# A change to a kernel

A Trainium2 kernel in raw Bass for eight cores. Each change is traced through the code before it is run; then its result is given, and at the end why.

## The inputs

From the reference program:

~~~python
kernel_name = 'mk_prb_d1_jaxref_2048_04d058'
def setup_inputs(seed: int = 0):
    np.random.seed(seed)
    _w = jnp.asarray
    def _L0_attn_setup():
        import jax, jax.numpy as jnp
        import numpy as np
        B, T, HID = (1, 2048, 2048)
        H = 16
        D = HID // H
        EPS = 1e-05
        def _layer_norm(x, eps=1e-05):
            mu = jnp.mean(x, axis=-1, keepdims=True)
            var = jnp.mean((x - mu) ** 2, axis=-1, keepdims=True)
            return (x - mu) * jax.lax.rsqrt(var + eps)
        def _feature_map(x, gamma, beta):
            return _layer_norm(x * gamma + beta)
        key = jax.random.key(seed)
        ks = jax.random.split(key, 8)
        s = HID ** (-0.5)
        return {'hidden_states': jax.random.normal(ks[0], (B, T, HID), jnp.float32), 'Wq': jax.random.normal(ks[1], (HID, HID), jnp.float32) * s, 'Wk': jax.random.normal(ks[2], (HID, HID), jnp.float32) * s, 'Wv': jax.random.normal(ks[3], (HID, HID), jnp.float32) * s, 'Wo': jax.random.normal(ks[4], (HID, HID), jnp.float32) * s, 'gamma': 1.0 + 0.1 * jax.random.normal(ks[5], (D,), jnp.float32), 'beta': 0.1 * jax.random.normal(ks[6], (D,), jnp.float32)}
    _L0_attn_in = _L0_attn_setup()
    def _L0_ffn_setup():
        import jax, jax.numpy as jnp
        import numpy as np
        HIDDEN = 2048
        INTER = 5632
        EPS = 1e-05
        def rms_norm(x, g):
            var = jnp.mean(x * x, axis=-1, keepdims=True)
            return x * jax.lax.rsqrt(var + EPS) * g
        def activation_quant(x):
            scale = 127.0 / jnp.clip(jnp.max(jnp.abs(x), axis=-1, keepdims=True), 1e-05, None)
            return jnp.clip(jnp.round(x * scale), -128, 127) / scale
        def weight_quant(w):
            scale = 1.0 / jnp.clip(jnp.mean(jnp.abs(w)), 1e-05, None)
            return jnp.clip(jnp.round(w * scale), -1, 1) / scale
        def ste(x, q):
            return x + jax.lax.stop_gradient(q - x)
        def bit_linear(x, w, g):
            xn = rms_norm(x, g)
            xq = ste(xn, activation_quant(xn))
            wq = ste(w, weight_quant(w))
            return xq @ wq.T
        key = jax.random.key(seed)
        k1, k2, k3 = jax.random.split(key, 3)
        x = jax.random.normal(k1, (4, 2048, HIDDEN), dtype=jnp.float32)
        gate_w = jax.random.normal(k2, (2 * INTER, HIDDEN), dtype=jnp.float32) * HIDDEN ** (-0.5)
        down_w = jax.random.normal(k3, (HIDDEN, INTER), dtype=jnp.float32) * INTER ** (-0.5)
        gate_norm_w = jnp.ones((HIDDEN,), dtype=jnp.float32)
        down_norm_w = jnp.ones((INTER,), dtype=jnp.float32)
        return {'x': x, 'gate_w': gate_w, 'down_w': down_w, 'gate_norm_w': gate_norm_w, 'down_norm_w': down_norm_w}
    _L0_ffn_in = _L0_ffn_setup()
    _d = {
        "L0_attn_hidden_states": _L0_attn_in["hidden_states"],
        "L0_attn_Wq": _L0_attn_in["Wq"],
        "L0_attn_Wk": _L0_attn_in["Wk"],
        "L0_attn_Wv": _L0_attn_in["Wv"],
        "L0_attn_Wo": _L0_attn_in["Wo"],
        "L0_attn_gamma": _L0_attn_in["gamma"],
        "L0_attn_beta": _L0_attn_in["beta"],
        "L0_ffn_gate_w": _L0_ffn_in["gate_w"],
        "L0_ffn_down_w": _L0_ffn_in["down_w"],
        "L0_ffn_gate_norm_w": _L0_ffn_in["gate_norm_w"],
        "L0_ffn_down_norm_w": _L0_ffn_in["down_norm_w"],
    }
    _x0 = _d["L0_attn_hidden_states"]
    _d["L0_attn_hidden_states"] = jax.random.normal(jax.random.fold_in(jax.random.key(seed), 1), (2, 4096, 2048), dtype=_x0.dtype)
    del _x0
    return _d
~~~

## The kernel

This version passes the check below. Parts that the changes do not touch are left out, as marked.

~~~python
import numpy as np
import ml_dtypes
from contextlib import ExitStack
import concourse.bass as bass
import concourse.mybir as mybir
from concourse.bass_utils import run_bass_kernel_spmd
F32 = mybir.dt.float32
BF16 = mybir.dt.bfloat16
I8 = mybir.dt.int8
AX = mybir.AxisListType
ALU = mybir.AluOpType
ACT = mybir.ActivationFunctionType
T = 4096
DM = 2048
H = 16
HD = 128
INTER = 5632
G2 = 2 * INTER
NT = 32
NOWN = 8
NG = 8
NB = H * NG
EPS = 1e-5
EPS_BF = float(np.float32(EPS).astype(ml_dtypes.bfloat16))
ZEPS = EPS * EPS * HD
CR = 12582912.0
NFI = INTER // 128
NPAIR = INTER // 512
VD = 130
N_GW = DM * G2
N_DW = INTER * DM
class Count:
    def __init__(self, h):
        self.h = h
        self.n = 0
    def did(self, ins, k=1):
        ins.then_inc(self.h, k)
        self.n += k
        return self.n
class Table:
    def __init__(self, known):
        self.known = known
        self.found = {}
    def __setitem__(self, key, n):
        self.found[key] = n
    def __getitem__(self, key):
        return self.known[key] if self.known else 1
def build_nc(known=None):
    nc = bass.Bass("TRN2", target_bir_lowering=False)
    at = Table(known)
    def din(name, shape, dt=F32):
        return nc.dram_tensor(name, shape, dt, kind="ExternalInput").ap()
    def dtmp(name, shape, dt=BF16):
        return nc.dram_tensor(name, shape, dt, kind="Internal").ap()
# ... lines 55 to 69 left out
    outd = nc.dram_tensor("outd", [NOWN * 128, DM], F32, kind="ExternalOutput").ap()
    vsc = dtmp("vsc", [H, 128, NT, VD])
    osc = dtmp("osc", [H, 128, NOWN * 128])
# ... lines 73 to 76 left out
    E = es.enter_context
    def sem(name):
        return Count(E(nc.semaphore(name)))
# ... lines 80 to 92 left out
    s_ow = sem("s_ow")
    s_osb = sem("s_osb")
    s_wo = [sem("s_wo0"), sem("s_wo1")]
    s_gw = [sem(f"s_gw{i}") for i in range(4)]
    s_xq = sem("s_xq")
# ... lines 98 to 105 left out
    def sb(name, cols, dt=F32, at_=None, side=None, parts=128):
        kw = {"side": side} if side else {}
        return (at_ or es).enter_context(nc.sbuf_tensor(name, [parts, cols], dt, **kw))
    def ps(name, at_, dt=F32):
        return at_.enter_context(nc.psum_tensor(name, [128, 512 if dt == F32 else 1024], dt))
# ... lines 111 to 123 left out
    thp = sb("thp", 2)
    thm = sb("thm", 2)
    rs_g = sb("rs_g", 8)
    rsg2 = sb("rsg2", 8)
# ... lines 128 to 145 left out
    wfp = [sb(f"wfp{i}", 1024) for i in range(2)]
# ... lines 147 to 168 left out
    sgn = [sb(f"sgn{i}", 1024, BF16, es_t, "right") for i in range(4)]
# ... lines 170 to 191 left out
    tern = [[sb("terng0", 16 * 512, BF16, es_g), sb("ternu0", 16 * 512, BF16, es_g)]]
    xqT = sb("xqT", NOWN * DM, BF16, es_g)
    dnw_s = sb("dnw_s", INTER, F32, es_g)
    silu = [sb(f"silu{i}", 512, F32, es_g) for i in range(2)]
# ... lines 196 to 199 left out
    O_sb = sb("O_sb", H * NOWN * 128, BF16, es_g)
# ... lines 201 to 206 left out
    gps = [ps(f"gps{i}", es_pg) for i in range(3)]
    ups = [ps(f"ups{i}", es_pg) for i in range(3)]
# ... lines 209 to 244 left out
    V_STORES = [(t // 4, b) for kind, t, b in [(i + (0,))[:3] for i in P1] if kind == "V" and t % 4 == 3]
    V_STORES += [(j, b) for b in (2, 3) for j in range(NG)]
    P1B = [(t, b) for b in (2, 3) for t in range(NT)]
    DEV_AT = {c: s for s, c in enumerate(range(5, 56, 7))}
    XQ_AT = {c: s for s, c in enumerate(range(9, 60, 7))}
    def width(n, half):
        return (4 * half + 4 - max(n % NG, 4 * half)) * 128
    def steps(n):
        return [(half, slot) for half in (0, 1) if n % NG < 4 * half + 4 for slot in range(4)]
    def diag(n, half):
        return half == (n % NG) // 4
    TH_BLOCK = 14 * NG + 1
    LAG = 3
    NS2 = 6
    SEQ = [("v", 0, 0, 0)]
    SHARE = {}
    LASTX, VX, UX = {}, {0: 0}, {}
    for n in range(NB):
        st = steps(n)
        for i, (half, slot) in enumerate(st):
# ... lines 265 to 271 left out
            if i == 4 and n == TH_BLOCK:
                SEQ.append(("t", n, 0, 0))
    def jobs_of(n):
        h, j = divmod(n, NG)
        got = [("k", n + 2, 0)] if n + 2 < NB else []
        if j >= 6 and h + 1 < H:
            got.append(("q", h + 1, j - 6))
        return got
    JOBS = [("k", 0, 0), ("q", 0, 0), ("q", 0, 1), ("k", 1, 0)]
    for n in range(NB):
        JOBS += jobs_of(n)
    JOB = {key: c for c, key in enumerate(JOBS)}
    O_TILES = [(0, 1, 2), (3, 4, 5), (6, 7)]
    O_LAST = {2: 0, 5: 1, 7: 2}
    def o_at(c):
        return c // 3, (c % 3) * VD
    N_G, N_D = 176, 88
# ... lines 289 to 298 left out
    N_S = N_1 + 64
    ABS_V = {}
# ... lines 301 to 305 left out
    NPAIRS = 8 * NPAIR
    PAIRS_AT = {}
# ... lines 308 to 311 left out
    NCH = NPAIR * NOWN
    CH_AT = {it: [c for c in range(NCH) if 2 + c // 3 == it] for it in range(4 * NOWN + 1)}
    NDT = 4 * (NFI // 2)
    DT_AT = {q: [q + 6] if q + 6 < NDT else [] for q in range(NDT)}
    DT_AT[0] = [4, 5, 6]
    DOWN_ORDER = {m: [1, 3, 5, 7, 0, 2, 4, 6] if m < 3 else list(range(NOWN)) for m in range(4)}
    DT_LAST = 4
    def barrier(eng, n):
        eng.sem_inc(bar.h, 1)
        eng.wait_ge(bar.h, 5 * n)
    def sync_program(sp):
# ... lines 323 to 325 left out
        def load_abs(a):
            if a >= N_S + 4:
                sp.wait_ge(dve.h, at["abs", a - 4])
            else:
                sp.wait_ge(act.h, at["abs", N_S - 1])
            k = (a - N_S) % 4
            at["abs_in", a] = s_abs[k].did(sp.dma_start(
                out=wfp[k][:], in_=gwt_r[:, a * 1024:(a + 1) * 1024]), 16)
# ... lines 334 to 347 left out
        def load_w(q):
            h, i = divmod(q, 4)
            src = wk_r if i < 2 else wq_r
            if q >= 2:
                sp.wait_ge(dve.h, at["fold", q - 2])
            at["wst", q] = s_wst[q % 2].did(sp.dma_start(
                out=wst[q % 2][:], in_=src[:, h * DM + (i % 2) * 1024:h * DM + (i % 2 + 1) * 1024]), 16)
        def store_xq(s):
            sp.wait_ge(act.h, at["xq_s", s])
            at["xqw0", s] = s_xqw[0].did(sp.dma_start(out=xqsc[s][:, 0:8, :], in_=xqst[0]), 16)
            sp.wait_ge(dve.h, at["xq_v", s])
            at["xqw", s] = s_xqw[1].did(sp.dma_start(out=xqsc[s][:, 8:16, :], in_=xqst[1]), 16)
# ... lines 360 to 373 left out
        def load_v(n):
            h, j = divmod(n, NG)
            if n >= 4:
                sp.wait_ge(pe.h, at["v_free", n - 4])
            at["v", n] = s_v[n % 4].did(sp.dma_start(out=vt[n % 4][:], in_=vsc[h, :, 4 * j:4 * j + 4, :]), 16)
        def store_o(h):
            sp.wait_ge(dve.h, at["ot_out", h])
            at["ow", h] = s_ow.did(sp.dma_start(out=osc[h], in_=oT[:]), 16)
        for n in range(3):
            load_v(n)
        load_w(4)
        load_w(5)
        for a in range(N_S, N_S + 4):
            load_abs(a)
        for n in range(NB):
            h, j = divmod(n, NG)
            for a in ABS_V.get(n - 1, ()):
                if a + 4 < N_G:
                    load_abs(a + 4)
            if n + 3 < NB:
                load_v(n + 3)
            if j < 4 and 4 * (h + 1) + j + 2 < 4 * H:
                load_w(4 * (h + 1) + j + 2)
            if j == 3 and h:
                store_o(h - 1)
            if n == 15 * NG + 2:
                sp.wait_ge(pe.h, at["job", JOB["k", 15 * NG + 3, 0]])
                for s in range(NOWN):
                    at["xq"] = s_xq.did(sp.dma_start(out=xqT[:, s * DM:(s + 1) * DM], in_=xqsc[s]), 16)
            if n == 15 * NG + 4:
                sp.wait_ge(pe.h, at["job", JOB["k", 15 * NG + 5, 0]])
                at["dnw"] = s_dnw.did(sp.dma_start(out=dnw_s[:], in_=dnwin), 16)
        store_o(H - 1)
        def store_h(it):
            g, s = divmod(it, NOWN)
            sp.wait_ge(dve.h, at["hg", it])
            at["hgw", it] = s_hgw[it % 4].did(sp.dma_start(
                out=hgscr[s][:, g * 512:(g + 1) * 512], in_=hgb[it % 4][:]), 16)
        sp.wait_ge(s_ow.h, s_ow.n)
        sp.wait_ge(pe.h, at["p2_mm"])
        sp.wait_ge(act.h, at["act_p2"])
        at["osb"] = s_osb.did(sp.dma_start(
            out=O_sb.ap().rearrange("p (h c) -> p h c", h=H), in_=osc.rearrange("h p c -> p h c")), 16)
        def load_abs_d(it):
            if it >= 2:
                sp.wait_ge(act.h, at["abs_d", it - 2])
            at["abs_in_d", it] = s_absD[it % 2].did(sp.dma_start(
                out=wfx[it % 2][:], in_=dwt_r[:, it * 1024:(it + 1) * 1024]), 16)
        load_abs_d(0)
        load_abs_d(1)
        for it in range(NCH):
            store_h(it)
            if it + 2 < NCH:
                load_abs_d(it + 2)
        for k in range(4):
            sp.wait_ge(s_hgw[k].h, s_hgw[k].n)
        def load_h(c):
            jc, s = divmod(c, NOWN)
            if c >= 6:
                sp.wait_ge(dve.h, at["hq", c - 6])
            at["hgr", c] = s_hgr[c % 6].did(sp.dma_start(
                out=hgr[c % 6][:], in_=hgscr[s][:, jc * 512:(jc + 1) * 512]), 16)
        def store_a(it):
            m, s = divmod(it, NOWN)
            if it % 2:
                sp.wait_ge(dve.h, at["wo_out", it])
            else:
                sp.wait_ge(act.h, at["wo_out", it])
            at["aw", it] = s_aw[it % 3].did(sp.dma_start(
                out=asc[s][:, m * 512:(m + 1) * 512], in_=atb[it % 3][:]), 16)
        sp.wait_ge(dve.h, at["hmax", NCH - 1])
        sp.wait_ge(act.h, at["abs_d", NCH - 1])
        for c in range(6):
            load_h(c)
        for it in range(4 * NOWN):
            if it:
                store_a(it - 1)
            for c in CH_AT[it + 1]:
                if c + 6 < NCH:
                    load_h(c + 6)
        store_a(4 * NOWN - 1)
# ... lines 455 to 457 left out
        def load_addends(m):
            for s in range(NOWN):
                if m:
                    sp.wait_ge(dve.h, at["xa_free", m - 1, s])
                s_xo[m % 2].did(sp.dma_start(
                    out=xob[s][:], in_=xown[s * 128:(s + 1) * 128, m * 512:(m + 1) * 512]), 16)
                at["xo", m] = s_xo[m % 2].did(sp.dma_start(
                    out=atr[s][:], in_=asc[s][:, m * 512:(m + 1) * 512]), 16)
# ... lines 466 to 475 left out
    def pool_program(po):
        def load_wv(m, free):
            if free is not None:
                po.wait_ge(pe.h, at[free])
            for f4 in range(4):
                at["wv", m, f4] = s_wv[m % 2][f4].did(po.dma_start(
                    out=wvb[m % 2][:, f4 * 2048:(f4 + 1) * 2048],
                    in_=wv_r[:, m * 8192 + f4 * 2048:m * 8192 + (f4 + 1) * 2048]), 16)
        load_wv(0, None)
        po.wait_ge(s_x[1].h, at["x", 1])
        load_wv(1, None)
        load_wv(2, ("v_mm", NT - 1, 0))
        load_wv(3, ("v_mm", NT - 1, 1))
        for s in range(1, NOWN):
            po.wait_ge(dve.h, at["xqb", s - 1])
            at["x", NT + s] = s_xw.did(po.dma_start(out=xf[0][:], in_=xown[s * 128:(s + 1) * 128, :]), 16)
        def load_pair(p):
            for u in range(2):
                i = 2 * p + u
                if i >= 4 and u == 0:
                    po.wait_ge(act.h, at["tern_read", i - 4])
                elif i >= 4:
                    po.wait_ge(dve.h, at["tern_read", i - 4])
                at["tern_in", i] = s_gw[i % 4].did(po.dma_start(
                    out=wfp[i % 4][:], in_=gwt_r[:, i * 1024:(i + 1) * 1024]), 16)
        po.wait_ge(s_misc.h, at["misc"])
        for x, (kind, n, half, slot) in enumerate(SEQ):
            if kind == "s" and diag(n, half):
                u = UX[x]
                po.wait_ge(act.h, at["s_read", x])
                at["mask", u] = pool.did(po.tensor_tensor(
                    s2[u % NS2][:, 0:128], s2[u % NS2][:, 0:128], maskb[:, slot * 128:(slot + 1) * 128], ALU.mult))
            if n == 14 * NG + 6 and x == LASTX[n]:
                for k in range(2):
# ... lines 510 to 515 left out
        def load_wo(m):
            if m < 2:
                po.wait_ge(pe.h, at["up", (NPAIR - 1) * NOWN - 1])
            else:
                po.wait_ge(pe.h, at["wo_free", m - 2])
            at["wo", m] = s_wo[m % 2].did(
                po.dma_start(out=wosb[m % 2][:], in_=wot_r[:, m * 8192:(m + 1) * 8192]), 16)
        def load_down(q):
            i = 2 * NPAIRS + q
            if q % 2 == 0:
                po.wait_ge(act.h, at["tern_read", i - 4])
            else:
                po.wait_ge(dve.h, at["tern_read", i - 4])
            at["tern_in", i] = s_gw[i % 4].did(po.dma_start(
                out=wfp[i % 4][:], in_=dwt_r[:, q * 1024:(q + 1) * 1024]), 16)
# ... lines 531 to 538 left out
    def tensor_program(te):
# ... lines 540 to 542 left out
        def transpose_tile(t):
            te.wait_ge(dve.h, at["ln", t])
            for b in range(2):
                if t:
                    if b == 0:
                        te.wait_ge(act.h, at["tp", t - 1, 0])
                    else:
                        te.wait_ge(dve.h, at["tp", t - 1, 1])
                for f in range(8):
                    ins = te.transpose(tp_ps[b][:, f * 128:(f + 1) * 128],
                                       xnb[t % 2][:, (b * 8 + f) * 128:(b * 8 + f + 1) * 128], ident[:])
                at["tp_mm", t, b] = pe.did(ins)
        def transpose_xq(s):
            te.wait_ge(dve.h, at["xqb", s])
            for b in range(2):
                if b == 0:
                    te.wait_ge(act.h, at["xq_s", s - 1] if s else at["tp", NT - 1, 0])
                else:
                    te.wait_ge(dve.h, at["xq_v", s - 1] if s else at["tp", NT - 1, 1])
                for f in range(8):
                    ins = te.transpose(tp_ps[b][:, f * 128:(f + 1) * 128],
                                       xnb[0][:, (b * 8 + f) * 128:(b * 8 + f + 1) * 128], ident[:])
                at["xq_mm", s, b] = pe.did(ins)
# ... lines 566 to 584 left out
        for c, (t, b) in enumerate(P1B):
            values(t, b)
            if c in XQ_AT:
                transpose_xq(XQ_AT[c])
        def project(key, lo, hi):
            kind, a, half = key
            c = JOB[key]
            h, j = divmod(a, NG) if kind == "k" else (a, 0)
            for f in range(lo, hi):
                if f == 0:
                    te.wait_ge(dve.h, at["w", kind, h])
                    if c >= 2:
                        te.wait_ge(dve.h, at["job_out", c - 2])
                    else:
                        te.wait_ge(act.h, at["v_copy", 127])
                        te.wait_ge(act.h, at["xq_s", NOWN - 1])
                        te.wait_ge(dve.h, at["xq_v", NOWN - 1])
                if kind == "k":
                    ins = te.matmul(j_ps[c % 2][:], wkf[h % 2][:, f * 128:(f + 1) * 128],
                                    xv[:, j, f, :], start=(f == 0), stop=(f == 15))
                else:
                    ins = te.matmul(j_ps[c % 2][:], wqf[:, f * 128:(f + 1) * 128],
                                    xv[:, 4 * half:4 * half + 4, f, 0:128], start=(f == 0), stop=(f == 15))
                if f == 15:
                    at["job", c] = pe.did(ins)
# ... lines 610 to 629 left out
        def output(x):
            kind, n, half, slot = SEQ[x]
            if kind != "s":
                return
            h, j = divmod(n, NG)
            u, w = UX[x], width(n, half)
            te.wait_ge(act.h, at["s_read", x])
            te.wait_ge(s_v[n % 4].h, at["v", n])
            if j == 0 and slot == 0:
                start_outputs(h, half)
            tiles = list(range(4 * half + 4 - w // 128, 4 * half + 4))
            if diag(n, half):
                tiles = tiles[1:] + tiles[:1]
            for c in tiles:
                if c == j:
                    te.wait_ge(pool.h, at["mask", u])
                bank, col = o_at(c)
                lo = w - (4 * half + 4 - c) * 128
                ins = te.matmul(o_ps[bank][:, col:col + HD + 1], s2[u % NS2][:, lo:lo + 128],
                                vt[n % 4][:, slot * VD:slot * VD + HD + 1], start=False, stop=(c == j and slot == 3 and j in O_LAST))
            at["o", u] = pe.did(ins)
            if half == 1 and slot == 3:
                at["v_free", n] = pe.n
            if slot == 3 and j in O_LAST and diag(n, half):
                at["z", h, O_LAST[j]] = pe.n
        def start_outputs(h, half):
            te.wait_ge(dve.h, at["qsq", h, half])
            for c in range(4 * half, 4 * half + 4):
                bank, col = o_at(c)
                if c % 3 == 0 and h:
                    te.wait_ge(dve.h, at["O", h - 1, bank])
                te.matmul(o_ps[bank][:, col:col + HD + 1], qsq[h % 2][:, c * 128:(c + 1) * 128],
                          eps_bf[:, 0:HD + 1], start=(c % 3 == 0), stop=False)
        def transpose_o(h):
            te.wait_ge(dve.h, at["O", h, 2])
            if h:
                te.wait_ge(dve.h, at["ot_out", h - 1])
            for c in range(NOWN):
                ins = te.transpose(ot_ps[:, c * 128:(c + 1) * 128], oq[:, c * 128:(c + 1) * 128], ident[:])
            at["ot", h] = pe.did(ins)
        for key in JOBS[0:4]:
            project(key, 0, 16)
        for x in range(len(SEQ)):
            score(x)
            if x in SHARE:
                n, (i, of) = SEQ[x][1], SHARE[x]
                jobs = jobs_of(n)
                lo, hi = 16 * len(jobs) * i // of, 16 * len(jobs) * (i + 1) // of
                for q, key in enumerate(jobs):
                    project(key, max(0, min(16, lo - 16 * q)), max(0, min(16, hi - 16 * q)))
            if x >= LAG:
                output(x - LAG)
            if x in SHARE and n % NG == 1 and i == 0 and n > NG:
                transpose_o(n // NG - 1)
        for x in range(len(SEQ) - LAG, len(SEQ)):
            output(x)
        at["p2_mm"] = pe.n
        te.wait_ge(s_xq.h, at["xq"])
        te.wait_ge(act.h, at["s_read", len(SEQ) - 1])
        te.wait_ge(dve.h, at["job_out", len(JOBS) - 1])
        te.wait_ge(dve.h, at["O", H - 1, 0])
        te.wait_ge(dve.h, at["O", H - 1, 1])
        for it in range(NCH):
            g, s = divmod(it, NOWN)
            b, r = it % 3, g % 2
            if it >= 3:
                te.wait_ge(act.h, at["silu", it - 3])
            for f in range(16):
                if s == 0 and f % 2 == 0:
                    te.wait_ge(dve.h, at["tern", 8 * g + f // 2, 0])
                ins = te.matmul(gps[b][:], xqT[:, s * DM + f * 128:s * DM + (f + 1) * 128],
                                tern[r][0][:, f * 512:(f + 1) * 512], start=(f == 0), stop=(f == 15))
            at["gate", it] = pe.did(ins)
            if it == 0:
                transpose_o(H - 1)
            if it >= 3:
                te.wait_ge(dve.h, at["h", it - 3])
            for f in range(16):
                if s == 0 and f % 2 == 0:
                    te.wait_ge(dve.h, at["tern", 8 * g + f // 2, 1])
                ins = te.matmul(ups[b][:], xqT[:, s * DM + f * 128:s * DM + (f + 1) * 128],
                                tern[r][1][:, f * 512:(f + 1) * 512], start=(f == 0), stop=(f == 15))
            at["up", it] = pe.did(ins)
        te.wait_ge(s_osb.h, at["osb"])
        te.wait_ge(dve.h, at["ot_out", H - 1])
        for it in range(4 * NOWN):
            m, s = divmod(it, NOWN)
            if s == 0:
                te.wait_ge(s_wo[m % 2].h, at["wo", m])
            if it >= 2 and it % 2 == 0:
                te.wait_ge(act.h, at["wo_out", it - 2])
            elif it >= 2:
                te.wait_ge(dve.h, at["wo_out", it - 2])
            for hc in range(16):
                ins = te.matmul(wops[it % 2][:], O_sb[:, hc * 1024 + s * 128:hc * 1024 + (s + 1) * 128],
                                wosb[m % 2][:, hc * 512:(hc + 1) * 512], start=(hc == 0), stop=(hc == 15))
            at["wo_mm", it] = pe.did(ins)
# ... lines 727 to 739 left out
        te.wait_ge(dve.h, at["wo_out", 4 * NOWN - 1])
        te.wait_ge(act.h, at["silu", NCH - 1])
        te.wait_ge(dve.h, at["h", NCH - 1])
        def down_tile(q, s):
            m, f2 = divmod(q, NFI // 2)
            for k in range(2):
                f = 2 * f2 + k
                ins = te.matmul(d_ps[s][:], hqT[:, s * INTER + f * 128:s * INTER + (f + 1) * 128],
                                dtern[q % 8][:, k * 512:(k + 1) * 512], start=(f == 0), stop=(f == NFI - 1))
            return ins
        for q in range(NDT - DT_LAST):
            m, f2 = divmod(q, NFI // 2)
            te.wait_ge(dve.h, at["dtern", q])
            for s in range(NOWN):
                if q == 0 and s == 0:
                    te.wait_ge(dve.h, at["hqT", NCH - 1])
                elif f2 == 0 and m and s % 2 == 0:
                    te.wait_ge(act.h, at["d_out", m - 1, s])
# ... lines 758 to 771 left out
    def vector_program(v):
        def own():
            if dve.n:
                v.wait_ge(dve.h, dve.n)
        did = dve.did
# ... lines 777 to 785 left out
        def scalar1(out, in_, c, op):
            own()
            return did(v.tensor_single_scalar(out, in_, c, op))
        def statistics(i):
            buf = xf[i % 2] if i < NT else xf[0]
            if i <= NT:
                v.wait_ge(s_x[i % 2].h, at["x", i])
            else:
                v.wait_ge(s_xw.h, at["x", i])
            own()
            for c in range(4):
                did(v.bn_stats(bst[:, c * 6:(c + 1) * 6], buf[:, c * 512:(c + 1) * 512]))
            own()
            at["ln_var", i] = did(v.bn_aggr(lnst[:, 0:2], bst[:]))
        def layernorm(t):
            statistics(t)
            v.wait_ge(act.h, at["ln_s", t])
            own()
            did(v.reciprocal(lnst[:, 3:4], lnst[:, 2:3]))
            if t >= 2:
                v.wait_ge(pe.h, at["tp_mm", t - 2, 1])
            own()
            at["ln", t] = did(v.tensor_scalar(xnb[t % 2][:], xf[t % 2][:], lnst[:, 0:1], lnst[:, 3:4],
                                              ALU.subtract, ALU.mult))
        def xq_out(s):
            v.wait_ge(pe.h, at["xq_mm", s, 1])
            if s:
                v.wait_ge(s_xqw[1].h, at["xqw", s - 1])
            own()
            at["xq_v", s] = did(v.tensor_copy(xqst[1], tp_ps[1][:]))
# ... lines 816 to 839 left out
        def fold(q):
# ... lines 841 to 849 left out
            if i < 2 and h >= 2:
                v.wait_ge(pe.h, at["job", JOB["k", NG * (h - 2) + NG - 1, 0]])
            elif i >= 2 and h >= 1:
                v.wait_ge(pe.h, at["job", JOB["q", h - 1, 1]])
            own()
            at["fold", q] = did(v.tensor_tensor(
                dst[:, (i % 2) * 8:(i % 2 + 1) * 8, :], buf,
                wmean.ap().unsqueeze(2).to_broadcast([128, 8, HD]), ALU.subtract))
            at["w", "k" if i < 2 else "q", h] = dve.n
        def projected(c):
            kind, a, half = JOBS[c]
            v.wait_ge(pe.h, at["job", c])
            if kind == "k":
                n = a
                if n >= 3:
                    v.wait_ge(pe.h, at["s", LASTX[n - 3]])
                own()
                at["job_out", c] = at["k", n] = did(v.tensor_single_scalar(
                    kT[n % 3][:], j_ps[c % 2][:], betc[:, 0:1], ALU.add))
                if n >= 2:
                    v.wait_ge(pe.h, at["s", VX[n - 2]])
                own()
                at["ksq", n] = did(v.tensor_tensor(ksq[n % 2][:], kT[n % 3][:], kT[n % 3][:], ALU.mult))
            else:
                h, cols = a, slice(half * 512, (half + 1) * 512)
                if h >= 2:
                    v.wait_ge(pe.h, at["s", LASTX[NG * (h - 1) - 1]])
                    v.wait_ge(pe.h, at["z", h - 2, 2])
                own()
                at["job_out", c] = at["q", h, half] = did(v.tensor_single_scalar(
                    qT[h % 2][:, cols], j_ps[c % 2][:], betc[:, 0:1], ALU.add))
                own()
                at["qsq", h, half] = did(v.scalar_tensor_tensor(
                    qsq[h % 2][:, cols], qT[h % 2][:, cols], EPS / EPS_BF, qT[h % 2][:, cols], ALU.mult, ALU.mult))
        def absolute(a):
            v.wait_ge(s_abs[(a - N_S) % 4].h, at["abs_in", a])
            own()
            at["abs", a] = did(v.reduce_sum(wabs_g[:, a:a + 1], wfp[(a - N_S) % 4][:], axis=AX.X,
                                            apply_absolute_value=True))
        def normalise(h, bank):
            k, c0 = len(O_TILES[bank]), O_TILES[bank][0]
            o = o_ps[bank][:, 0:k * VD].rearrange("p (c d) -> p c d", d=VD)
            r = st1[:, c0:c0 + k]
            v.wait_ge(pe.h, at["z", h, bank])
            own()
            did(v.tensor_single_scalar(r.rearrange("p (c d) -> p c d", d=1), o[:, :, HD:HD + 1], ZEPS, ALU.add))
            own()
            did(v.reciprocal(r, r))
            if h and bank == 0:
                v.wait_ge(pe.h, at["ot", h - 1])
            own()
            at["O", h, bank] = did(v.tensor_tensor(
                oq[:, c0 * 128:(c0 + k) * 128].rearrange("p (c d) -> p c d", d=128), o[:, :, 0:HD],
                r.unsqueeze(2).to_broadcast([128, k, HD]), ALU.mult))
        def turned(h):
            v.wait_ge(pe.h, at["ot", h])
            if h:
                v.wait_ge(s_ow.h, at["ow", h - 1])
            own()
            at["ot_out", h] = did(v.tensor_copy(oT[:], ot_ps[:]))
# ... lines 910 to 937 left out
        def threshold_parts():
            v.wait_ge(act.h, at["act_abs"])
            own()
            at["th_part"] = did(v.reduce_sum(wabs_s[:, 0:1], wabs_g[:], axis=AX.X))
        def threshold(k, n_el):
            th = thp[:, k:k + 1]
            scalar1(th, wsum[:, k:k + 1], 1.0 / n_el, ALU.mult)
            scalar1(th, th, EPS, ALU.max)
            scalar1(th, th, 0.5, ALU.mult)
            at["th", k] = scalar1(thm[:, k:k + 1], th, -1.0, ALU.mult)
        def thresholds():
            v.wait_ge(act.h, at["wsum"])
            threshold(0, N_GW)
            at["rsg2"] = scalar1(rsg2[:], rs_g[:], thp[:, 0:1], ALU.mult)
            scalar1(rsg2u[:], rsg2[:], -2.0, ALU.mult)
        def gate_up_pair(p):
            g, f2 = divmod(p, 8)
            cols = slice(f2 * 1024, (f2 + 1) * 1024)
            w = wfp[(2 * p + 1) % 4]
            v.wait_ge(s_gw[(2 * p + 1) % 4].h, at["tern_in", 2 * p + 1])
            if p >= 16 and f2 == 0:
                v.wait_ge(pe.h, at["up", (g - 2) * NOWN + NOWN - 1])
            elif p == 0:
                v.wait_ge(pe.h, at["job", JOB["q", H - 1, 1]])
                v.wait_ge(pe.h, at["job", JOB["k", 15 * NG + 1, 0]])
            own()
            did(v.tensor_single_scalar(sgn[2][:], w[:], thp[:, 0:1], ALU.is_ge))
            own()
            at["tern_read", 2 * p + 1] = at["tern", p, 1] = did(v.scalar_tensor_tensor(
                tern[g % 2][1][:, cols], w[:], thm[:, 0:1], sgn[2][:], ALU.is_le, ALU.subtract))
            v.wait_ge(act.h, at["sign", 2 * p])
            own()
            at["tern_add", 2 * p] = at["tern", p, 0] = did(v.tensor_add(
                tern[g % 2][0][:, cols], sgn[0][:], sgn[1][:]))
        for n in range(NB):
            h, j = divmod(n, NG)
            if j < 4 and h + 1 < H:
                fold(4 * (h + 1) + j)
            if j == 0 and h:
                normalise(h - 1, 2)
# ... lines 978 to 980 left out
                normalise(h, 0)
            if j == 7:
                normalise(h, 1)
            for a in ABS_V.get(n, ()):
                absolute(a)
            if n == TH_BLOCK - 1:
                threshold_parts()
            if n == TH_BLOCK + 1:
                thresholds()
            if h == H - 1:
                gate_up_pair(j)
            for key in jobs_of(n):
                projected(JOB[key])
        normalise(H - 1, 2)
        v.wait_ge(s_dnw.h, at["dnw"])
        for it in range(NCH):
            g, s = divmod(it, NOWN)
            if it == 1:
                turned(H - 1)
            for p in PAIRS_AT[it]:
                gate_up_pair(p)
            v.wait_ge(act.h, at["silu", it])
            v.wait_ge(pe.h, at["up", it])
            if it >= 2:
                v.wait_ge(act.h, at["h_sq", it - 2])
            own()
            at["h", it] = did(v.scalar_tensor_tensor(hh[it % 2][:], ups[it % 3][:], rsg2u[:, s:s + 1],
                                                     silu[it % 2][:], ALU.mult, ALU.mult))
            if it >= 4:
                v.wait_ge(s_hgw[it % 4].h, at["hgw", it - 4])
            own()
            at["hg", it] = did(v.tensor_tensor(hgb[it % 4][:], hh[it % 2][:], dnw_s[:, g * 512:(g + 1) * 512],
                                               ALU.mult))
            own()
            at["hmax", it] = did(v.reduce_max(mxh[:, s * NPAIR + g:s * NPAIR + g + 1], hgb[it % 4][:], axis=AX.X,
                             apply_absolute_value=True))
        v.wait_ge(act.h, at["h_sq", NCH - 1])
        own()
        did(v.reduce_sum(st1[:, 0:8].rearrange("p (s o) -> p s o", o=1),
                         ssqh.ap().rearrange("p (s g) -> p s g", s=NOWN), axis=AX.X))
        did(v.reduce_max(st2[:, 0:8].rearrange("p (s o) -> p s o", o=1),
                         mxh.ap().rearrange("p (s g) -> p s g", s=NOWN), axis=AX.X))
        at["h_ms"] = scalar1(st1[:, 0:8], st1[:, 0:8], 1.0 / INTER, ALU.mult)
        v.wait_ge(act.h, at["h_rt"])
        own()
        did(v.reciprocal(st1[:, 0:8], st1[:, 8:16]))
        own()
        did(v.tensor_tensor(st2[:, 0:8], st2[:, 0:8], st1[:, 0:8], ALU.mult))
        scalar1(st2[:, 0:8], st2[:, 0:8], EPS, ALU.max)
        own()
# ... lines 1031 to 1034 left out
        scalar1(rsd2[:], st2[:, 0:8], 1.0 / 127.0, ALU.mult)
        v.wait_ge(act.h, at["abs_d", NCH - 1])
        own()
        at["th_part_d"] = did(v.reduce_sum(wabs_s[:, 1:2], wabs_d[:], axis=AX.X))
        def down_chunk(q):
# ... lines 1040 to 1049 left out
            w = wfp[i % 4]
            v.wait_ge(s_gw[i % 4].h, at["tern_in", i])
            own()
            did(v.tensor_scalar(sgn[2][:], w[:], thp[:, 1:2], 2.0, ALU.is_ge, ALU.mult))
            at["tern_read", i] = did(v.tensor_scalar(sgn[3][:], w[:], thm[:, 1:2], 2.0, ALU.is_le, ALU.mult))
            own()
            at["dtern", q] = did(v.tensor_sub(dtern[q % 8][:], sgn[2][:], sgn[3][:]))
        for it in range(4 * NOWN):
# ... lines 1058 to 1103 left out
    def scalar_program(sc):
        def own():
            if act.n:
                sc.wait_ge(act.h, act.n)
        did = act.did
        sc.wait_ge(dve.h, at["memset"])
        xv = xnT.ap().rearrange("p (j f c) -> p j f c", j=NG, f=16)
        def deviation(t):
            sc.wait_ge(dve.h, at["ln_var", t])
            at["ln_s", t] = did(sc.activation(lnst[:, 2:3], lnst[:, 1:2], ACT.Sqrt, bias=EPS))
        def deviation_rms(s):
            sc.wait_ge(dve.h, at["ln_var", NT + s])
            at["ln_s", NT + s] = did(sc.activation(lnst[:, 2:3], lnst[:, 1:2], ACT.Sqrt, bias=EPS * EPS,
                                                   scale=1.0 + EPS))
# ... lines 1118 to 1134 left out
        def load_abs(a):
            at["abs_in", a] = s_absS[a % 2].did(sc.dma_start(
                out=wfp[a % 2][:], in_=gwt_r[:, a * 1024:(a + 1) * 1024]), 16)
        def absolute(a):
            sc.wait_ge(s_absS[a % 2].h, at["abs_in", a])
            at["abs", a] = did(sc.activation(wfp[a % 2][:], wfp[a % 2][:], ACT.Abs,
                                             accum_out=wabs_g[:, a:a + 1]))
            if a + 2 < N_S:
                own()
                load_abs(a + 2)
        deviation(0)
        deviation(1)
        for i, item in enumerate(P1):
# ... lines 1148 to 1150 left out
            if item[0] == "T":
                t = item[1]
                sc.wait_ge(pe.h, at["tp_mm", t, 0])
                at["tp", t, 0] = did(sc.copy(
                    xv[:, t // 4, 0:8, (t % 4) * 128:(t % 4 + 1) * 128],
                    tp_ps[0].ap().rearrange("p (f c) -> p f c", f=8)))
                if t + 2 < NT:
                    deviation(t + 2)
# ... lines 1159 to 1170 left out
                s = XQ_AT[c]
                sc.wait_ge(pe.h, at["xq_mm", s, 0])
                if s:
                    sc.wait_ge(s_xqw[0].h, at["xqw0", s - 1])
                at["xq_s", s] = did(sc.copy(xqst[0], tp_ps[0][:]))
        def signs(i, k):
            w = wfp[i % 4]
            sc.wait_ge(s_gw[i % 4].h, at["tern_in", i])
            sc.wait_ge(dve.h, at["th", k])
            if i >= 2:
                sc.wait_ge(dve.h, at["tern_add", i - 2])
            did(sc.activation(sgn[0][:], w[:], ACT.Sign, bias=thm[:, k:k + 1]))
            at["tern_read", i] = at["sign", i] = did(sc.activation(sgn[1][:], w[:], ACT.Sign, bias=thp[:, k:k + 1]))
        for x, (kind, n, half, slot) in enumerate(SEQ):
            sc.wait_ge(pe.h, at["s", x])
            c = (n % 4) * 4
            if kind == "t":
                at["s_read", x] = at["wsum"] = did(sc.copy(wsum[:, 0:1], s_ps[x % 2][:, 0:1]))
            elif kind == "v":
                at["s_read", x] = did(sc.activation(lnv[:, c:c + 4], s_ps[x % 2][:, 0:4], ACT.Ln,
                                                    scale=1.0 / HD, bias=EPS))
                own()
                at["rk", n] = did(sc.activation(rk[:, c:c + 4], lnv[:, c:c + 4], ACT.Exp, scale=-0.5))
            else:
                u, w = UX[x], width(n, half)
                if u >= NS2:
                    sc.wait_ge(pe.h, at["o", u - NS2])
                sc.wait_ge(act.h, at["rk", n])
                at["s_read", x] = did(sc.activation(s2[u % NS2][:, 0:w], s_ps[x % 2][:, 0:w], ACT.Square,
                                                    scale=rk[:, c + slot:c + slot + 1]))
                if n >= 15 * NG and half == 1 and slot == 1:
                    signs(2 * (n - 15 * NG), 0)
        at["act_p2"] = act.n
        for it in range(NCH):
            g, s = divmod(it, NOWN)
            for p in PAIRS_AT[it]:
                signs(2 * p, 0)
            sc.wait_ge(pe.h, at["gate", it])
            sc.wait_ge(dve.h, at["rsg2"])
            if it >= 2:
                sc.wait_ge(dve.h, at["h", it - 2])
            at["silu", it] = did(sc.activation(silu[it % 2][:], gps[it % 3][:], ACT.Silu, scale=rsg2[:, s:s + 1]))
            sc.wait_ge(dve.h, at["h", it])
            at["h_sq", it] = did(sc.activation(hdump[:], hh[it % 2][:], ACT.Square,
                                               accum_out=ssqh[:, s * NPAIR + g:s * NPAIR + g + 1]))
            sc.wait_ge(s_absD[it % 2].h, at["abs_in_d", it])
            at["abs_d", it] = did(sc.activation(wfx[it % 2][:], wfx[it % 2][:], ACT.Abs, accum_out=wabs_d[:, it:it + 1]))
        sc.wait_ge(dve.h, at["h_ms"])
        at["h_rt"] = did(sc.activation(st1[:, 8:16], st1[:, 0:8], ACT.Sqrt, bias=EPS))
        for it in range(4 * NOWN):
            if it == 3:
                sc.wait_ge(pe.h, at["wsum_d"])
                at["wsum", 1] = did(sc.copy(wsum[:, 1:2], d_ps[0][:, 0:1]))
            for c in CH_AT[it + 1]:
# ... lines 1225 to 1227 left out
                at["h8", c] = did(sc.activation(hgr[c % 6][:], hgr[c % 6][:], ACT.Identity,
                                                scale=qsh[:, s:s + 1], bias=CR))
            if it % 2 == 0:
                sc.wait_ge(pe.h, at["wo_mm", it])
# ... lines 1232 to 1234 left out
            if it in (4 * NOWN - 4, 4 * NOWN - 2):
                signs(2 * NPAIRS + it - (4 * NOWN - 4), 1)
        for q in range(NDT):
            m, f2 = divmod(q, NFI // 2)
            for d in DT_AT[q]:
                if d % 2 == 0:
                    signs(2 * NPAIRS + d, 1)
            if f2 == NFI // 2 - 1:
                for s in range(0, NOWN, 2):
# ... lines 1244 to 1258 left out
_NC_CACHE = None
def _chunk_major_gw(gw):
    gwt = np.ascontiguousarray(gw.T)
    g3 = gwt.reshape(8, 2, 128, 22, 512)
    arr = np.empty((128, 11, 8, 2, 2, 512), dtype=np.float32)
    arr[:, :, :, 0] = g3[:, :, :, 0:11].transpose(2, 3, 0, 1, 4)
    arr[:, :, :, 1] = g3[:, :, :, 11:22].transpose(2, 3, 0, 1, 4)
    return np.ascontiguousarray(arr.reshape(128, 176 * 1024))
def _chunk_major_dw(dw):
    dwt = np.ascontiguousarray(dw.T)
    d3 = dwt.reshape(22, 2, 128, 4, 512)
    dr = d3.transpose(2, 3, 0, 1, 4)
    return np.ascontiguousarray(dr).reshape(128, 88 * 1024)
def _columns(w):
    return np.ascontiguousarray(w.T.reshape(16, 128, 4, 512).transpose(1, 2, 0, 3).reshape(128, 4 * 16 * 512))
def _heads(w):
    return np.ascontiguousarray(w.T.reshape(16, 128, H, HD).transpose(1, 2, 0, 3).reshape(128, H * DM))
# ... lines 1276 to 1313 left out
def kernel(**inputs):
    global _NC_CACHE
    in_maps, own_tiles_all = _host_prepare(inputs)
    if _NC_CACHE is None:
        _NC_CACHE = build_nc()
# ... lines 1319 to 1328 left out
~~~

## The check

Each version is built for the chip and then run in the instruction-level simulator with its race detector on. The run must end, and the outputs must be finite and agree with the reference within bounds. A version can fail by a data race, a semaphore race, a deadlock, NaN or inf, wrong values, a read of memory that it has not written, or a refusal by the build. The simulator fills memory that was never written with NaN and refuses most reads of bytes that still belong to an earlier tile.

## Change 1, to the kernel above

~~~diff
--- before.py
+++ after.py
@@ -403,24 +403,24 @@
             if n == 15 * NG + 4:
                 sp.wait_ge(pe.h, at["job", JOB["k", 15 * NG + 5, 0]])
                 at["dnw"] = s_dnw.did(sp.dma_start(out=dnw_s[:], in_=dnwin), 16)
-        store_o(H - 1)
         def store_h(it):
             g, s = divmod(it, NOWN)
             sp.wait_ge(dve.h, at["hg", it])
             at["hgw", it] = s_hgw[it % 4].did(sp.dma_start(
                 out=hgscr[s][:, g * 512:(g + 1) * 512], in_=hgb[it % 4][:]), 16)
-        sp.wait_ge(s_ow.h, s_ow.n)
-        sp.wait_ge(pe.h, at["p2_mm"])
-        sp.wait_ge(act.h, at["act_p2"])
-        at["osb"] = s_osb.did(sp.dma_start(
-            out=O_sb.ap().rearrange("p (h c) -> p h c", h=H), in_=osc.rearrange("h p c -> p h c")), 16)
         def load_abs_d(it):
             if it >= 2:
                 sp.wait_ge(act.h, at["abs_d", it - 2])
             at["abs_in_d", it] = s_absD[it % 2].did(sp.dma_start(
                 out=wfx[it % 2][:], in_=dwt_r[:, it * 1024:(it + 1) * 1024]), 16)
+        sp.wait_ge(pe.h, at["p2_mm"])
         load_abs_d(0)
         load_abs_d(1)
+        store_o(H - 1)
+        sp.wait_ge(s_ow.h, s_ow.n)
+        sp.wait_ge(act.h, at["act_p2"])
+        at["osb"] = s_osb.did(sp.dma_start(
+            out=O_sb.ap().rearrange("p (h c) -> p h c", h=H), in_=osc.rearrange("h p c -> p h c")), 16)
         for it in range(NCH):
             store_h(it)
             if it + 2 < NCH:
@@ -492,7 +492,7 @@
         def load_pair(p):
             for u in range(2):
                 i = 2 * p + u
-                if i >= 4 and u == 0:
+                if i >= 20 and u == 0:
                     po.wait_ge(act.h, at["tern_read", i - 4])
                 elif i >= 4:
                     po.wait_ge(dve.h, at["tern_read", i - 4])
@@ -667,6 +667,21 @@
             for c in range(NOWN):
                 ins = te.transpose(ot_ps[:, c * 128:(c + 1) * 128], oq[:, c * 128:(c + 1) * 128], ident[:])
             at["ot", h] = pe.did(ins)
+        def gate_up(it, u, lo, hi):
+            g, s = divmod(it, NOWN)
+            bank = ups[it % 3] if u else gps[(it + 2) % 3]
+            if lo == 0 and it >= 3:
+                if u:
+                    te.wait_ge(dve.h, at["h", it - 3])
+                else:
+                    te.wait_ge(act.h, at["silu", it - 3])
+            for f in range(lo, hi):
+                if s == 0 and f % 2 == 0:
+                    te.wait_ge(dve.h, at["tern", 8 * g + f // 2, u])
+                ins = te.matmul(bank[:], xqT[:, s * DM + f * 128:s * DM + (f + 1) * 128],
+                                tern[g % 2][u][:, f * 512:(f + 1) * 512], start=(f == 0), stop=(f == 15))
+            if hi == 16:
+                at["up" if u else "gate", it] = pe.did(ins)
         for key in JOBS[0:4]:
             project(key, 0, 16)
         for x in range(len(SEQ)):
@@ -677,6 +692,11 @@
                 lo, hi = 16 * len(jobs) * i // of, 16 * len(jobs) * (i + 1) // of
                 for q, key in enumerate(jobs):
                     project(key, max(0, min(16, lo - 16 * q)), max(0, min(16, hi - 16 * q)))
+                if n >= NB - 2:
+                    if n == NB - 2 and i == 0:
+                        te.wait_ge(s_xq.h, at["xq"])
+                        te.wait_ge(dve.h, at["job_out", len(JOBS) - 1])
+                    gate_up(0, n - NB + 2, 3 * i, 3 * i + 3)
             if x >= LAG:
                 output(x - LAG)
             if x in SHARE and n % NG == 1 and i == 0 and n > NG:
@@ -684,32 +704,17 @@
         for x in range(len(SEQ) - LAG, len(SEQ)):
             output(x)
         at["p2_mm"] = pe.n
-        te.wait_ge(s_xq.h, at["xq"])
         te.wait_ge(act.h, at["s_read", len(SEQ) - 1])
-        te.wait_ge(dve.h, at["job_out", len(JOBS) - 1])
         te.wait_ge(dve.h, at["O", H - 1, 0])
         te.wait_ge(dve.h, at["O", H - 1, 1])
-        for it in range(NCH):
-            g, s = divmod(it, NOWN)
-            b, r = it % 3, g % 2
-            if it >= 3:
-                te.wait_ge(act.h, at["silu", it - 3])
-            for f in range(16):
-                if s == 0 and f % 2 == 0:
-                    te.wait_ge(dve.h, at["tern", 8 * g + f // 2, 0])
-                ins = te.matmul(gps[b][:], xqT[:, s * DM + f * 128:s * DM + (f + 1) * 128],
-                                tern[r][0][:, f * 512:(f + 1) * 512], start=(f == 0), stop=(f == 15))
-            at["gate", it] = pe.did(ins)
-            if it == 0:
-                transpose_o(H - 1)
-            if it >= 3:
-                te.wait_ge(dve.h, at["h", it - 3])
-            for f in range(16):
-                if s == 0 and f % 2 == 0:
-                    te.wait_ge(dve.h, at["tern", 8 * g + f // 2, 1])
-                ins = te.matmul(ups[b][:], xqT[:, s * DM + f * 128:s * DM + (f + 1) * 128],
-                                tern[r][1][:, f * 512:(f + 1) * 512], start=(f == 0), stop=(f == 15))
-            at["up", it] = pe.did(ins)
+        for u in range(2):
+            gate_up(0, u, 12, 16)
+        gate_up(1, 0, 0, 16)
+        transpose_o(H - 1)
+        gate_up(1, 1, 0, 16)
+        for it in range(2, NCH):
+            for u in range(2):
+                gate_up(it, u, 0, 16)
         te.wait_ge(s_osb.h, at["osb"])
         te.wait_ge(dve.h, at["ot_out", H - 1])
         for it in range(4 * NOWN):
@@ -965,6 +970,15 @@
             own()
             at["tern_read", 2 * p + 1] = at["tern", p, 1] = did(v.scalar_tensor_tensor(
                 tern[g % 2][1][:, cols], w[:], thm[:, 0:1], sgn[2][:], ALU.is_le, ALU.subtract))
+            if p < 8:
+                w = wfp[2 * p % 4]
+                v.wait_ge(s_gw[2 * p % 4].h, at["tern_in", 2 * p])
+                own()
+                did(v.tensor_scalar(sgn[2][:], w[:], thp[:, 0:1], 2.0, ALU.is_ge, ALU.mult))
+                at["tern_read", 2 * p] = did(v.tensor_scalar(sgn[3][:], w[:], thm[:, 0:1], 2.0, ALU.is_le, ALU.mult))
+                own()
+                at["tern", p, 0] = did(v.tensor_sub(tern[g % 2][0][:, cols], sgn[2][:], sgn[3][:]))
+                return
             v.wait_ge(act.h, at["sign", 2 * p])
             own()
             at["tern_add", 2 * p] = at["tern", p, 0] = did(v.tensor_add(
@@ -987,15 +1001,15 @@
                 threshold_parts()
             if n == TH_BLOCK + 1:
                 thresholds()
+            for key in jobs_of(n):
+                projected(JOB[key])
             if h == H - 1:
                 gate_up_pair(j)
-            for key in jobs_of(n):
-                projected(JOB[key])
         normalise(H - 1, 2)
         v.wait_ge(s_dnw.h, at["dnw"])
         for it in range(NCH):
             g, s = divmod(it, NOWN)
-            if it == 1:
+            if it == 2:
                 turned(H - 1)
             for p in PAIRS_AT[it]:
                 gate_up_pair(p)
@@ -1177,7 +1191,7 @@
             w = wfp[i % 4]
             sc.wait_ge(s_gw[i % 4].h, at["tern_in", i])
             sc.wait_ge(dve.h, at["th", k])
-            if i >= 2:
+            if i > 16:
                 sc.wait_ge(dve.h, at["tern_add", i - 2])
             did(sc.activation(sgn[0][:], w[:], ACT.Sign, bias=thm[:, k:k + 1]))
             at["tern_read", i] = at["sign", i] = did(sc.activation(sgn[1][:], w[:], ACT.Sign, bias=thp[:, k:k + 1]))
@@ -1198,8 +1212,6 @@
                 sc.wait_ge(act.h, at["rk", n])
                 at["s_read", x] = did(sc.activation(s2[u % NS2][:, 0:w], s_ps[x % 2][:, 0:w], ACT.Square,
                                                     scale=rk[:, c + slot:c + slot + 1]))
-                if n >= 15 * NG and half == 1 and slot == 1:
-                    signs(2 * (n - 15 * NG), 0)
         at["act_p2"] = act.n
         for it in range(NCH):
             g, s = divmod(it, NOWN)
@@ -1209,7 +1221,7 @@
             sc.wait_ge(dve.h, at["rsg2"])
             if it >= 2:
                 sc.wait_ge(dve.h, at["h", it - 2])
-            at["silu", it] = did(sc.activation(silu[it % 2][:], gps[it % 3][:], ACT.Silu, scale=rsg2[:, s:s + 1]))
+            at["silu", it] = did(sc.activation(silu[it % 2][:], gps[(it + 2) % 3][:], ACT.Silu, scale=rsg2[:, s:s + 1]))
             sc.wait_ge(dve.h, at["h", it])
             at["h_sq", it] = did(sc.activation(hdump[:], hh[it % 2][:], ACT.Square,
                                                accum_out=ssqh[:, s * NPAIR + g:s * NPAIR + g + 1]))
~~~

### Trace

1. The hunks in order.
- SP: `load_abs_d(0)` and `load_abs_d(1)` (wfx, s_absD) move to directly behind the `p2_mm` wait. `store_o(H - 1)`, the s_ow wait, the `act_p2` wait and the O_sb load follow them.
- Pool `load_pair`: even chunks i < 20 wait on the dve count instead of act.
- PE: new `gate_up(it, u, lo, hi)`. Gate banks become `gps[(it + 2) % 3]`. Gate 0 and up 0 begin inside steps n = 126 and 127. `transpose_o(H - 1)` follows gate 1.
- DVE `gate_up_pair`: p < 8 builds the gate ternary itself through sgn[2] and sgn[3].
- DVE loop: `projected` now precedes `gate_up_pair(j)`. `turned(H - 1)` moves to it == 2.
- ACT: `tern_add` is waited only for i > 16, the signs in phase 2 are gone, and Silu reads the rotated gps bank.

2. SP order. Does `load_abs_d(0)` write wfx while ACT still works in phase 2? `at["p2_mm"] = pe.n` is the count of the last `output`, which ran after `te.wait_ge(act.h, at["s_read", x])` for the last x. With the signs gone, `act_p2` is that same last s_read, so `p2_mm` implies it. Could wfx share bytes with oT or oq, which are no longer finished first? The placement lines are left out. In the old order hgb[0] was already written while oq(15) was still being transposed, but that speaks only for hgb. This point stays open as a small risk.

3. `s_ow.n` is read after `store_o(H - 1)` has run in the builder, so it is 16·16 = 256, the full total. The O_sb load therefore still follows every store of osc, and `p2_mm` and `act_p2` still come ahead of it.

4. Does the delayed `store_o` form a cycle? It waits on `ot_out` 15, which DVE makes at it = 2.
- DVE trips 0 and 1 need silu 0 and 1 and up 0 and 1. hgb is first waited at it = 4.
- ACT trips 0 and 1 need `abs_in_d` 0 and 1, which SP now issues before `store_o`. ACT trip 2 emits silu 2 before it asks for `abs_in_d` 2.
- PE runs gate 0, up 0, gate 1, then `transpose_o(15)`, which needs O 15,2 from DVE before its trip loop, then up 1.
- At it = 2 DVE waits on ot 15, which is ahead of up 1 on PE and so is met.
- SP then stores, loads O_sb and reaches `store_h(0)`, so hgw 0 arrives for DVE trip 4. No ring exists. With `turned` left at it == 1 it would also have closed; the move only delays it.

5. Pool counts. i = 4..18 even wait for `tern_read` 0..14, made by DVE for p = 0..7. i = 20 waits for `tern_read` 16, which ACT makes for p = 8. The bound 20 is exact. In DVE's p < 8 branch both tensor_scalar reads of `w` precede or carry the `tern_read` count, so the wfp slot is safe to refill.

6. The DVE branch. sgn[2] is read by the scalar_tensor_tensor and then rewritten: `own()` stands between them. sgn[3] was last read by the previous pair's tensor_sub, again behind `own()`. The sub follows `own()`; the Trainium skill says that the drain alone does not protect a same-engine read after a write, and this wait does. Values: 2·[w ≥ th] − 2·[w ≤ −th] is −2, 0 or 2, as the two Signs summed to. `thp[:, 0:1]` is an fp32 [128,1] scalar and 2.0 an immediate, the form that `down_chunk` prints. Threshold 0 is made by DVE at n = 114, before n = 120.

7. ACT's first signs now has i = 16 with no `tern_add` wait: sgn[0] and sgn[1] have no earlier DVE reader. i = 18 waits on `tern_add` 16, which pair 8 writes. For `load_down`, i = 176 looks to `tern_add` 174, which p = 87 sets. No printed reader of "sign" below 16 is left, because the p < 8 branch returns first.

8. PE in phase 2. At n = 126, j = 6, `steps` gives half 1 only, four slots; the SHARE fill is left out. With i = 0..3 the slices are f 0–2, 3–5, 6–8, 9–11, and the later `gate_up(0, u, 12, 16)` completes 16. n = 127 does likewise for up. start is set at f = 0 only and stop at f = 15 only. The ternary waits reach p = 5 in the slices, and p = 6 and 7 after the outputs.

9. Is any bank still owned by another user? The old code waited on s_read, job_out, O 0 and O 1 before six banks gps and ups, which points to s_ps, j_ps, o_ps[0] and o_ps[1] lying beneath. The allocation is left out. gps[2] and ups[0] are the third and fourth banks and are guarded by `job_out` of the last job; that fits the order s, s, j, j, o, o. `jobs_of` gives nothing at n = 126 and 127, since n + 2 < 128 fails and h + 1 < 16 fails, so both j banks are idle after k 127 is copied. Gate 1 on gps[0], gate 2 on gps[1], up 1 and up 2 come after the s_read and O waits. Gate 3 returns to gps[2] behind silu 0, and up 3 to ups[0] behind h 0. ACT uses the same `(it + 2) % 3`. The Trainium skill says that first_mm clears a whole bank; gate 0 and up 0 each have their own bank, so interleaving with score and output is harmless.

10. Can PE at n = 126 block what it waits for? s_xq: SP's load at n = 122 waits for job k 123, finished in PE's n = 121. tern p ≤ 5: DVE makes these through n = 125, after `projected` of k 127, which PE finishes at n = 125. `normalise(15, 1)` belongs to DVE's n = 127, later than p = 5 and 6. tern 7 comes behind it and needs z 15,1 from outputs of n = 125, issued during n = 126. For p = 5 Pool must load i = 10 and 11, which wait on pair 3 at n = 123. The exact Pool positions are left out; the old ACT signs needed pair j by slot 1 of its own step, so loads run ahead. The `projected` reordering ties `tern_read` to job n + 2. For j ≥ 4 that job ends behind slot 0's output of the same step, so it needs that slot's mask; for j < 4 it needs half 0's masks; these matter only if Pool loads mid-step.

11. Completion counts: `gate` 0 and `up` 0 increment only at hi == 16, after `p2_mm`, so silu and hh are written no earlier than before relative to the phase 2 outputs. xqT is read behind the whole s_xq total of eight DMAs.

12. Weighing. No printed line shows a fault. The riskiest new access is the early gate 0 group in gps[2], closed by `te.wait_ge(dve.h, at["job_out", len(JOBS) - 1])` if j_ps lies there. Next is the early wfx load, held by the `p2_mm` wait. What remains rests on placements that are left out; the forecast is a pass.

Verdict before the run: it passes the check (chance of passing: 77 in 100).

### Result

The version passed the check.

## Why change 1 passed

A near version deadlocked:

~~~text
DeadlockException: Deadlock detected!
simulate(): machine quiescent with 5 timeline(s) still parked — deadlock:
  Core 0: ACT waits for SP, SP waits for DVE, DVE waits for ACT.
  Core 0: ACT is stuck at I-34831 (EventSemaphore, just before kernel.py:1229): s_absD0 (Sem122) is 0 and must be >= 16. SP I-732 (DMACopy, kernel.py:420) would add 16, but comes 6 instructions after I-726, where SP is stuck; 43 more instructions would add to it.
[cut]
~~~

From that version to this one:

~~~diff
--- before.py
+++ after.py
@@ -404,5 +404,4 @@
                 sp.wait_ge(pe.h, at["job", JOB["k", 15 * NG + 5, 0]])
                 at["dnw"] = s_dnw.did(sp.dma_start(out=dnw_s[:], in_=dnwin), 16)
-        store_o(H - 1)
         def store_h(it):
             g, s = divmod(it, NOWN)
@@ -410,9 +409,4 @@
             at["hgw", it] = s_hgw[it % 4].did(sp.dma_start(
                 out=hgscr[s][:, g * 512:(g + 1) * 512], in_=hgb[it % 4][:]), 16)
-        sp.wait_ge(s_ow.h, s_ow.n)
-        sp.wait_ge(pe.h, at["p2_mm"])
-        sp.wait_ge(act.h, at["act_p2"])
-        at["osb"] = s_osb.did(sp.dma_start(
-            out=O_sb.ap().rearrange("p (h c) -> p h c", h=H), in_=osc.rearrange("h p c -> p h c")), 16)
         def load_abs_d(it):
             if it >= 2:
@@ -420,6 +414,12 @@
             at["abs_in_d", it] = s_absD[it % 2].did(sp.dma_start(
                 out=wfx[it % 2][:], in_=dwt_r[:, it * 1024:(it + 1) * 1024]), 16)
+        sp.wait_ge(pe.h, at["p2_mm"])
         load_abs_d(0)
         load_abs_d(1)
+        store_o(H - 1)
+        sp.wait_ge(s_ow.h, s_ow.n)
+        sp.wait_ge(act.h, at["act_p2"])
+        at["osb"] = s_osb.did(sp.dma_start(
+            out=O_sb.ap().rearrange("p (h c) -> p h c", h=H), in_=osc.rearrange("h p c -> p h c")), 16)
         for it in range(NCH):
             store_h(it)
~~~

The place that could most easily have broken is SP's order between phases. `store_o(H - 1)` waits for `ot_out` 15, which DVE makes in `turned(H - 1)` at `it == 2`. Before that, DVE's trips 0 and 1 each wait for ACT's silu. ACT runs in order: its trip 0 ends with the wait on `s_absD[0]` for `load_abs_d(0)`, and silu 1 comes only after it.

In this version `load_abs_d(0)` and `load_abs_d(1)` are issued behind `sp.wait_ge(pe.h, at["p2_mm"])` and ahead of `store_o(H - 1)`. ACT can therefore finish trips 0 and 1 and issue silu 2, DVE reaches `turned`, and SP's store is released.

The near version kept `store_o(H - 1)` first. Its message shows the ring: ACT waits for SP with s_absD0 at 0, needing 16; the DMACopy that would add 16, I-732, comes 6 instructions after I-726, where SP is stuck; SP waits for DVE and DVE for ACT. The message does not name SP's wait, but the code fixes it. In the near version the wait on `ot_out` 15 is followed by the store, the waits on s_ow, `p2_mm` and `act_p2`, the O_sb load and then `load_abs_d(0)`, which is the sixth instruction behind it, and it is the only wait on DVE among them. DVE's wait is in its trip 1, since ACT's trip 0 has already passed its wait on h 0. It is likely the one on silu 1, or one on a sign of the same ACT trip, as `PAIRS_AT` is left out. The rule, from the code and the message, is that a queue stuck at a wait issues nothing behind it.

On a chip. No chip run of this version is shown, and a pass in the simulator leaves that open.

The trace in hindsight. The forecast was right. Step 4 decided it: it walked SP, DVE, ACT and PE through trips 0 to 2 and named `abs_in_d` 0 and 1 as issued before `store_o`.

Step 2 has a false statement, "hgb[0] was already written while oq(15) was still being transposed": in the old order PE transposed after gate 0 and before up 0, and hgb[0] needs up 0, so the transpose came first. Step 7 names the wrong function in "For `load_down`, i = 176 looks to `tern_add` 174": that wait is in ACT's `signs`, while Pool's `load_down` waits for `tern_read` 172.

Steps 2, 9 and 10 rested on left-out placements and Pool positions; the pass settles them for the simulator only.

To carry over. When a store that waits on a later phase's work is moved on an in-order DMA queue, check that every load which that phase needs to reach the awaited point is issued ahead of the store.
